# A change to a kernel

A Trainium2 kernel in Tile. Each change is traced through the code before it is run; then its result is given, and at the end why.

## The inputs

From the reference program:

~~~python
kernel_name = 'mk_decoder_preln_d2_seqx_r4_bdb4b0'
~~~

The reference program's inputs, by name, type and shape:

~~~text
x: float32 [32, 128, 256]
ctx_1024: float32 [32, 128, 256]
L0_attn_Wq: float32 [256, 256]
L0_attn_bq: float32 [256]
L0_attn_Wk: float32 [256, 256]
L0_attn_bk: float32 [256]
L0_attn_Wv: float32 [256, 256]
L0_attn_bv: float32 [256]
L0_xattn_W_Q: float32 [16, 256, 16]
L0_xattn_W_K: float32 [16, 256, 16]
L0_xattn_W_V: float32 [16, 256, 16]
L0_xattn_g_w: float32 [256, 256]
L0_xattn_g_b: float32 [256]
L0_xattn_out_w: float32 [256, 256]
L0_xattn_out_b: float32 [256]
L0_ffn_Wg: float32 [256, 8]
L0_ffn_W1: float32 [8, 256, 512]
L0_ffn_W2: float32 [8, 256, 512]
L0_ffn_W3: float32 [8, 512, 256]
L1_attn_omega_proj_w: float32 [2016, 256]
L1_attn_omega_proj_b: float32 [2016]
L1_attn_omega_out_w: float32 [256, 64]
L1_attn_omega_out_b: float32 [256]
L1_attn_vq_proj_in_w: float32 [64, 256]
L1_attn_vq_proj_in_b: float32 [64]
L1_attn_vq_proj_out_w: float32 [256, 64]
L1_attn_vq_proj_out_b: float32 [256]
L1_attn_codebook: float32 [64, 64]
L1_attn_omega_mix: float32 []
L1_attn_vq_mix: float32 []
L1_attn_norm_w: float32 [256]
L1_xattn_Wq: float32 [256, 256]
L1_xattn_bq: float32 [256]
L1_xattn_Wk: float32 [256, 16]
L1_xattn_bk: float32 [16]
L1_xattn_Wv: float32 [256, 16]
L1_xattn_bv: float32 [16]
L1_ffn_routing_W: float32 [8, 256]
L1_ffn_expert_bias: float32 [8]
L1_ffn_sW1: float32 [256, 128]
L1_ffn_sb1: float32 [128]
L1_ffn_sW2: float32 [128, 256]
L1_ffn_sb2: float32 [256]
L1_ffn_rW1: float32 [8, 256, 128]
L1_ffn_rb1: float32 [8, 128]
L1_ffn_rW2: float32 [8, 128, 256]
L1_ffn_rb2: float32 [8, 256]
~~~

## The kernel

This version passes the check below. Parts that the changes do not touch are left out, as marked.

~~~python
from contextlib import ExitStack
import concourse.bass as bass
from concourse import mybir
from concourse._compat import with_exitstack
from concourse.masks import make_identity
F32 = mybir.dt.float32
AF = mybir.ActivationFunctionType
ALU = mybir.AluOpType
AX = mybir.AxisListType
P = 128
B = 32
D = 256
NC = D // P
GB = 4
NG = B // GB
GT = GB * P
H = 16
HD = 16
E = 8
FF0 = 512
NF0 = FF0 // P
OM = 64
LN_EPS = 1e-5
GN_EPS = 1e-5
RMS_EPS = 1e-6
NORM_EPS = 1e-12
ROWS = dict(
    A_bq=(0, 256), B_gb=(256, 256), B_ob=(512, 256), E_bv=(768, 16), E_bq=(784, 256),
    F_eb=(1040, 8), F_sb2=(1048, 256), D_vib=(1304, 64), D_vob=(1368, 256),
)
N_ROWS = 1624
COLS = dict(A_bk=(0, 2), A_bv=(2, 2), E_bk=(4, 1), F_rb1=(5, 8), F_sb1=(13, 1))
N_COLS = 14
WB = dict(q=(0, 256), k=(256, 256), v=(512, 272), kr=(784, 128), g=(912, 256), o=(1168, 256))
N_WB = 1424
class K:
    def __init__(self, ctx, tc, ins, out):
        self.ctx, self.tc, self.nc, self.ins, self.out = ctx, tc, tc.nc, ins, out
        nc = self.nc
        self.const = const = ctx.enter_context(tc.tile_pool(name="const", bufs=1))
        self.ps = ctx.enter_context(
            tc.tile_pool(name="ps", bufs=4, space=bass.MemoryType.PSUM)
        )
        self.lnp = ctx.enter_context(tc.tile_pool(name="ln", bufs=2))
        self.n = 0
        self.x = [const.tile([P, GB, D], F32, name=f"x{g}", tag=f"x{g}") for g in range(NG)]
        self.load_x(0)
        self.rows = self.load("rows", [1, N_ROWS])
        self.cols = self.load("cols", [P, N_COLS])
        self.ident = const.tile([P, P], F32, name="ident", tag="ident")
        make_identity(nc, self.ident)
        self.ones = const.tile([1, P], F32, name="ones", tag="ones")
        nc.vector.memset(self.ones, 1.0)
        self.mhalf = const.tile([P, GB * H], F32, name="mhalf", tag="mhalf")
        nc.vector.memset(self.mhalf, -0.5)
        self.half = const.tile([P, GB * E], F32, name="half", tag="half")
        nc.vector.memset(self.half, 0.5)
        self.kp = [
            const.tile([P, GT], F32, name=f"kp{g}", tag=f"kp{g}") for g in range(NG)
        ]
        self.vp = [
            const.tile([P, GB, HD + 1], F32, name=f"vp{g}", tag=f"vp{g}") for g in range(NG)
        ]
        for t in self.vp:
            nc.gpsimd.memset(t[:, :, HD : HD + 1], 1.0)
    def load(self, name, shape):
        t = self.const.tile(shape, F32, name=f"w_{name}", tag=f"w_{name}")
        self.nc.sync.dma_start(out=t, in_=self.ins[name])
        return t
    def load_x(self, g):
        src = self.ins["x"].rearrange("b p d -> p b d")
        self.nc.sync.dma_start(out=self.x[g], in_=src[:, g * GB : (g + 1) * GB, :])
    def load_rest(self):
        for g in range(1, NG):
            self.load_x(g)
        self.wB = self.load("wB", [P, NC, N_WB])
        self.wg0 = self.load("wg0", [P, NC, E])
        self.tri = self.load("tri", [P, E, E])
        self.wE = self.load("wE", [P, NC, D])
        self.wr1 = self.load("wr1", [P, NC, E])
        self.rw1 = self.load("rw1", [P, E, NC, P])
        self.rw2 = self.load("rw2", [P, E, D])
        self.sw1 = self.load("sw1", [P, NC, P])
        self.sw2 = self.load("sw2", [P, D])
        self.rb2 = self.load("rb2", [E, D])
    def row(self, name):
        o, n = ROWS[name]
        return self.rows[0:1, o : o + n]
    def col(self, name, i=0):
        o = COLS[name][0] + i
        return self.cols[:, o : o + 1]
    def wb(self, name, c):
        o, n = WB[name]
        return self.wB[:, c, o : o + n]
    def bank(self, shape, tag="m"):
        self.n += 1
        return self.ps.tile(shape, F32, name=f"ps{self.n}", tag=tag)
    def rsqrt(self, out, in_, n):
        self.nc.gpsimd.tensor_tensor(out, in_, self.mhalf[: in_.shape[0], 0:n], ALU.pow)
    def bias_mm(self, out, name, m=P, stop=True):
        self.nc.tensor.matmul(out, lhsT=self.ones[0:1, 0:m], rhs=self.row(name), start=False, stop=stop)
    def project(self, out, xT, w, i, bias=None):
        for c in range(NC):
            self.nc.tensor.matmul(
                out, lhsT=xT[:, c, i * P : (i + 1) * P], rhs=w(c),
                start=c == 0, stop=c == NC - 1 and bias is None,
            )
        if bias is not None:
            self.bias_mm(out, bias)
    def layernorm(self, g, pool=None, name="h"):
        nc = self.nc
        x = self.x[g]
        st = self.lnp.tile([P, GB, 6], F32, name="ln_st")
        mv = self.lnp.tile([P, GB, 2], F32, name="ln_mv")
        ve = self.lnp.tile([P, GB], F32, name="ln_ve")
        rs = self.lnp.tile([P, GB], F32, name="ln_rs")
        h = (pool or self.lnp).tile([P, GB, D], F32, name=name)
        for i in range(GB):
            nc.vector.bn_stats(st[:, i, :], x[:, i, :])
            nc.vector.bn_aggr(mv[:, i, :], st[:, i, :])
        nc.vector.tensor_scalar_add(ve, mv[:, :, 1], LN_EPS)
        self.rsqrt(rs, ve, GB)
        for i in range(GB):
            nc.vector.tensor_scalar(
                h[:, i, :], x[:, i, :], mv[:, i, 0:1], rs[:, i : i + 1], ALU.subtract, ALU.mult
            )
        return h
    def transposed(self, out, h):
        nc = self.nc
        for c in range(NC):
            pt = self.bank([P, GB, P])
            for i in range(GB):
                nc.tensor.transpose(pt[:, i, :], h[:, i, c * P : (c + 1) * P], self.ident)
            to = out[:, c, :].rearrange("p (i t) -> p i t", i=GB)
            if c == 0:
                nc.scalar.copy(to, pt)
            else:
                nc.vector.tensor_copy(to, pt)
        return out
    def ranks(self, pool, v):
        nc = self.nc
        by_e = v.unsqueeze(3).to_broadcast([P, GB, E, E])
        by_j = v.unsqueeze(2).to_broadcast([P, GB, E, E])
        gt = pool.tile([P, GB, E, E], F32, name="rk_gt")
        eq = pool.tile([P, GB, E, E], F32, name="rk_eq")
        rank = pool.tile([P, GB, E], F32, name="rk")
        nc.vector.tensor_tensor(gt, by_j, by_e, ALU.is_gt)
        nc.vector.tensor_tensor(eq, by_j, by_e, ALU.is_equal)
        nc.vector.tensor_mul(eq, eq, self.tri.unsqueeze(1).to_broadcast([P, GB, E, E]))
        nc.vector.tensor_add(gt, gt, eq)
        nc.vector.tensor_reduce(rank, gt, AX.X, ALU.add)
        return rank
def stage_a(k):
    nc, tc = k.nc, k.tc
    with (
        tc.tile_pool(name="a1", bufs=1) as p1,
        tc.tile_pool(name="a2", bufs=2) as p2,
    ):
        wA = p1.tile([P, NC, 3 * D], F32, name="a_w")
        nc.scalar.dma_start(out=wA, in_=k.ins["wA"])
        k.load_rest()
        for g in range(NG):
            h = k.layernorm(g)
            hT = k.transposed(p2.tile([P, NC, GT], F32, name="a_hT"), h)
            soft = {}
            for what, w0 in (("k", D), ("v", 2 * D)):
                e = p2.tile([P, NC, GB, P], F32, name=f"a_e{what}")
                rs = p2.tile([P, NC, GB], F32, name=f"a_rs{what}")
                mx = p2.tile([P, NC, GB], F32, name=f"a_mx{what}")
                sm = p2.tile([P, NC, GB], F32, name=f"a_sm{what}")
# ... lines 171 to 189 left out
            eq = p2.tile([P, GB, D], F32, name="a_eq")
            mq = p2.tile([P, GB], F32, name="a_mq")
            sq = p2.tile([P, GB], F32, name="a_sq")
            rq = p2.tile([P, GB], F32, name="a_rq")
# ... lines 194 to 205 left out
            qT = p2.tile([P, NC, GB, P], F32, name="a_qT")
            for c in range(NC):
# ... lines 208 to 213 left out
                nc.gpsimd.tensor_tensor(
                    ev[:, c], ev[:, c], rv[:, c, :].unsqueeze(2).to_broadcast([P, GB, P]), ALU.mult
                )
            v = p2.tile([P, GB, D], F32, name="a_v")
            for i2 in range(GB // 2):
                pt = k.bank([P, 2, D])
                for u in range(2):
                    for c in range(NC):
                        nc.tensor.transpose(
                            pt[:, u, c * P : (c + 1) * P], ev[:, c, 2 * i2 + u, :], k.ident
                        )
                nc.scalar.copy(v[:, 2 * i2 : 2 * i2 + 2, :], pt)
            pa = k.bank([P, GB, P])
            for i in range(GB):
# ... lines 228 to 232 left out
            at = p2.tile([P, GB, P], F32, name="a_at")
            nc.scalar.copy(at, pa)
            for i2 in range(GB // 2):
                po = k.bank([P, 2, D])
                for u in range(2):
                    i = 2 * i2 + u
                    nc.tensor.matmul(po[:, u, :], lhsT=at[:, i, :], rhs=v[:, i, :], start=True, stop=True)
                for u in range(2):
                    i = 2 * i2 + u
                    nc.vector.scalar_tensor_tensor(
                        k.x[g][:, i, :], po[:, u, :], rq[:, i : i + 1], k.x[g][:, i, :],
                        ALU.mult, ALU.add,
                    )
def stage_b(k):
    nc, tc = k.nc, k.tc
    with (
        tc.tile_pool(name="b1", bufs=1) as p1,
        tc.tile_pool(name="b2", bufs=2) as p2,
    ):
        trig = p1.tile([P, 2, 2 * D], F32, name="b_trig")
        nc.sync.dma_start(out=trig, in_=k.ins["trig"])
        decay = p1.tile([P, 4, 4, P], F32, name="b_decay")
        nc.sync.dma_start(out=decay, in_=k.ins["decay"])
        cos, sin = trig[:, 0, :], trig[:, 1, :]
        sin2 = sin.rearrange("p (m two) -> p m two", two=2)
        pads = []
        for i in range(2):
            t = p1.tile([P, 2 * H, 2 * HD], F32, name=f"b_pad{i}")
            nc.gpsimd.memset(t, 0.0)
            pads.append(t)
        src = k.ins["ctx"].rearrange("b p d -> p b d")
        for g in range(NG):
            cg = p2.tile([P, GB, D], F32, name="b_c")
            nc.sync.dma_start(out=cg, in_=src[:, g * GB : (g + 1) * GB, :])
            cT = k.transposed(p2.tile([P, NC, GT], F32, name="b_cT"), cg)
            h = k.layernorm(g)
            hT = k.transposed(p2.tile([P, NC, GT], F32, name="b_hT"), h)
            pk = k.bank([P, GT])
            for c in range(NC):
                nc.tensor.matmul(pk, lhsT=k.wb("kr", c), rhs=cT[:, c, :], start=c == 0, stop=c == NC - 1)
            nc.scalar.activation(k.kp[g], pk, AF.Identity, bias=k.col("E_bk"))
            cen = p2.tile([P, GB, H, HD], F32, name="b_cen")
            gate = p2.tile([P, GB, D], F32, name="b_gate")
            for i in range(GB):
                pqk = k.bank([P, 2 * D])
                k.project(pqk[:, 0:D], hT, lambda c: k.wb("q", c), i)
                k.project(pqk[:, D : 2 * D], cT, lambda c: k.wb("k", c), i)
                pv = k.bank([P, D + HD])
                for c in range(NC):
                    nc.tensor.matmul(
                        pv, lhsT=cT[:, c, i * P : (i + 1) * P], rhs=k.wb("v", c), start=c == 0, stop=False
                    )
                k.bias_mm(pv[:, D : D + HD], "E_bv")
                v = p2.tile([P, D], F32, name="b_v")
                nc.scalar.copy(v, pv[:, 0:D])
                nc.scalar.copy(k.vp[g][:, i, 0:HD], pv[:, D : D + HD])
                ra = p2.tile([P, 2 * D], F32, name="b_ra")
                rb = p2.tile([P, 2 * D], F32, name="b_rb")
# ... lines 291 to 303 left out
                qkT = p2.tile([P, 2, 4, P], F32, name="b_qkT")
# ... lines 305 to 311 left out
                sim = p2.tile([P, 4, 4, P], F32, name="b_sim")
                for r in range(4):
                    rows = slice(32 * r, 32 * r + HD)
                    psim = k.bank([P, 4, P], "s")
                    for j in range(4):
# ... lines 317 to 319 left out
                        )
                    nc.vector.tensor_mul(sim[:, r], psim, decay[:, r])
                pr = k.bank([P, H, HD])
                for hh in range(H):
                    nc.tensor.matmul(
                        pr[:, hh, :], lhsT=sim[:, hh % 4, hh // 4, :], rhs=v[:, hh * HD : (hh + 1) * HD],
                        start=True, stop=True,
                    )
                mu = p2.tile([P, H], F32, name="b_mu")
                nc.vector.tensor_reduce(mu, pr, AX.X, ALU.add)
                nc.vector.tensor_scalar_mul(mu, mu, 1.0 / HD)
                nc.vector.tensor_sub(cen[:, i], pr, mu.unsqueeze(2).to_broadcast([P, H, HD]))
                pg = k.bank([P, D])
                k.project(pg, hT, lambda c: k.wb("g", c), i, "B_gb")
                nc.scalar.activation(gate[:, i, :], pg, AF.Silu)
            cen3 = cen.rearrange("p i h d -> p (i h) d")
            sq = p1.tile([P, GB * H, HD], F32, name="b_sq")
            nc.gpsimd.tensor_tensor(sq, cen3, cen3, ALU.mult)
            var = p2.tile([P, GB * H], F32, name="b_var")
            nc.vector.tensor_reduce(var, sq, AX.X, ALU.add)
            nc.vector.tensor_scalar(var, var, 1.0 / HD, GN_EPS, ALU.mult, ALU.add)
            rs = p2.tile([P, GB * H], F32, name="b_rs")
            k.rsqrt(rs, var, GB * H)
            nc.vector.tensor_mul(cen3, cen3, rs.unsqueeze(2).to_broadcast([P, GB * H, HD]))
            nc.gpsimd.tensor_tensor(gate, gate, cen.rearrange("p i h d -> p i (h d)"), ALU.mult)
            rT = k.transposed(p2.tile([P, NC, GT], F32, name="b_rT"), gate)
            for i2 in range(GB // 2):
                po = k.bank([P, 2, D])
                for u in range(2):
                    k.project(po[:, u, :], rT, lambda c: k.wb("o", c), 2 * i2 + u, "B_ob")
                xs = k.x[g][:, 2 * i2 : 2 * i2 + 2, :]
                nc.vector.tensor_add(xs, po, xs)
def stage_c(k):
    nc, tc = k.nc, k.tc
    with (
        tc.tile_pool(name="c1", bufs=1) as p1,
        tc.tile_pool(name="cw", bufs=2) as pw,
        tc.tile_pool(name="c2", bufs=2) as p2,
        tc.tile_pool(name="c3", bufs=3) as p3,
    ):
        hTs, ws = [], []
        for g in range(NG):
            h = k.layernorm(g)
            hT = k.transposed(p1.tile([P, NC, GT], F32, name=f"c_hT{g}"), h)
            hTs.append(hT)
            pl = k.bank([P, GB, E])
            for i in range(GB):
                k.project(pl[:, i, :], hT, lambda c: k.wg0[:, c, :], i)
            lg = p2.tile([P, GB, E], F32, name="c_lg")
            nc.vector.tensor_copy(lg, pl)
            rank = k.ranks(p2, lg)
            sel, top = [], []
            for n in range(2):
                s = p2.tile([P, GB, E], F32, name=f"c_sel{n}")
                nc.vector.tensor_single_scalar(s, rank, float(n), ALU.is_equal)
                m = p2.tile([P, GB, E], F32, name=f"c_m{n}")
                nc.vector.tensor_mul(m, s, lg)
                t = p2.tile([P, GB], F32, name=f"c_top{n}")
                nc.vector.tensor_reduce(t, m, AX.X, ALU.add)
                sel.append(s)
                top.append(t)
            ex = p2.tile([P, GB], F32, name="c_ex")
            nc.vector.tensor_sub(ex, top[1], top[0])
            nc.scalar.activation(ex, ex, AF.Exp)
            p = p2.tile([P, GB], F32, name="c_p")
            nc.vector.tensor_scalar_add(p, ex, 1.0)
            nc.vector.reciprocal(p, p)
            q = p2.tile([P, GB], F32, name="c_q")
            nc.vector.tensor_mul(q, ex, p)
            w = p1.tile([P, GB, E], F32, name=f"c_w{g}")
            nc.vector.tensor_mul(w, sel[0], p.unsqueeze(2).to_broadcast([P, GB, E]))
            nc.vector.tensor_mul(sel[1], sel[1], q.unsqueeze(2).to_broadcast([P, GB, E]))
            nc.vector.tensor_add(w, w, sel[1])
            ws.append(w)
        for e in range(E):
            w12 = pw.tile([P, 2, NC, FF0], F32, name="c_w12")
            nc.sync.dma_start(out=w12, in_=k.ins["w12"][e])
            w3 = pw.tile([P, NF0, D], F32, name="c_w3")
            nc.scalar.dma_start(out=w3, in_=k.ins["w3"][e])
            for g in range(NG):
                hid = p2.tile([P, NF0, GT], F32, name="c_hid")
                for f in range(NF0):
                    pu = [k.bank([P, GT], "s") for _ in range(2)]
                    for n in range(2):
                        for c in range(NC):
                            nc.tensor.matmul(
                                pu[n], lhsT=w12[:, n, c, f * P : (f + 1) * P], rhs=hTs[g][:, c, :],
                                start=c == 0, stop=c == NC - 1,
                            )
                    su = p3.tile([P, GT], F32, name="c_su")
                    nc.scalar.activation(su, pu[0], AF.Silu)
                    nc.vector.tensor_mul(hid[:, f, :], pu[1], su)
                for i2 in range(GB // 2):
                    py = k.bank([P, 2, D])
                    for u in range(2):
                        i = 2 * i2 + u
                        for f in range(NF0):
                            nc.tensor.matmul(
                                py[:, u, :], lhsT=hid[:, f, i * P : (i + 1) * P], rhs=w3[:, f, :],
                                start=f == 0, stop=f == NF0 - 1,
                            )
                    for u in range(2):
                        i = 2 * i2 + u
                        xs = k.x[g][:, i, :]
                        nc.vector.scalar_tensor_tensor(
                            xs, py[:, u, :], ws[g][:, i, e : e + 1], xs, ALU.mult, ALU.add
                        )
def stage_d(k):
    nc, tc = k.nc, k.tc
    NE = OM * OM
    with (
        tc.tile_pool(name="d1", bufs=1) as p1,
        ExitStack() as late,
    ):
        names = dict(vin=[P, NC, OM], vout=[OM, D], code=[OM, OM], wout=[OM, D], mix=[P, 2], normw=[P, D],
                     ob=[OM, D], oba=[OM, 2, OM], iota=[B, OM])
        w = {}
        for name, shape in names.items():
            w[name] = p1.tile(shape, F32, name=f"d_{name}")
            nc.scalar.dma_start(out=w[name], in_=k.ins[name])
        mean = p1.tile([P, 1], F32, name="d_mean")
        nc.vector.memset(mean, 1.0 / P)
        hm = p1.tile([P, NC, B], F32, name="d_hm")
        hmn = p1.tile([P, NC, B], F32, name="d_hmn")
        om = p1.tile([OM, B, OM], F32, name="d_om")
        ys = []
        with tc.tile_pool(name="dw", bufs=1) as pw:
            wu = pw.tile([P, NC, OM, OM], F32, name="d_wu")
            for c in range(NC):
                nc.sync.dma_start(out=wu[:, c], in_=k.ins["wu"][:, c])
            phm = k.bank([P, NC, B])
            for g in range(NG):
                y = k.layernorm(g, p1, f"d_y{g}")
                ys.append(y)
                for i in range(GB):
                    for c in range(NC):
                        b = g * GB + i
                        nc.tensor.matmul(
                            phm[:, c, b : b + 1], lhsT=y[:, i, c * P : (c + 1) * P], rhs=mean,
                            start=True, stop=True,
                        )
            nc.vector.tensor_copy(hm, phm)
            nc.vector.tensor_scalar_mul(hmn, hm, -1.0)
            ba = p1.tile([OM, OM], F32, name="d_ba")
            nc.vector.tensor_sub(ba, w["oba"][:, 0, :], w["oba"][:, 1, :])
            NJ = 512 // B
# ... lines 466 to 482 left out
        p2 = late.enter_context(tc.tile_pool(name="d2", bufs=2))
        G = p1.tile([OM, B, OM], F32, name="d_G")
        NB = 8
        for b8 in range(B // NB):
# ... lines 487 to 491 left out
            m2 = p2.tile([OM, NB, OM], F32, name="d_m2")
# ... lines 493 to 504 left out
        def normalized(v, n, name):
            sq = p1.tile([n, OM], F32, name=f"d_sq{name}")
            ss = p1.tile([n, 1], F32, name=f"d_ss{name}")
            nc.scalar.activation(sq, v, AF.Square, accum_out=ss)
            nc.gpsimd.tensor_tensor(ss, ss, k.half[0:n, 0:1], ALU.pow)
            nc.vector.tensor_scalar_max(ss, ss, NORM_EPS)
            nc.vector.reciprocal(ss, ss)
            vn = p1.tile([n, OM], F32, name=f"d_vn{name}")
            nc.vector.tensor_scalar_mul(vn, v, ss)
            return vn
        def flipped(v, n, name):
            pt = k.bank([OM, n])
            nc.tensor.transpose(pt, v, k.ident[0:n, 0:n])
            t = p1.tile([OM, n], F32, name=f"d_t{name}")
            nc.vector.tensor_copy(t, pt)
            return t
# ... lines 521 to 524 left out
        vi = p1.tile([B, OM], F32, name="d_vi")
# ... lines 526 to 530 left out
        sc = p1.tile([B, OM], F32, name="d_sc")
        nc.vector.tensor_copy(sc, psc)
        best = p1.tile([B, 1], F32, name="d_best")
        nc.vector.tensor_reduce(best, sc, AX.X, ALU.max)
        nc.vector.tensor_scalar(sc, sc, best, -float(OM), ALU.is_equal, ALU.mult)
        nc.vector.tensor_add(sc, sc, w["iota"])
# ... lines 537 to 541 left out
        vo = p1.tile([B, OM], F32, name="d_vo")
# ... lines 543 to 548 left out
        add = p1.tile([OM, D], F32, name="d_add")
# ... lines 550 to 555 left out
        for g in range(NG):
# ... lines 557 to 560 left out
            xh = p2.tile([OM, GB, P], F32, name="d_xh")
# ... lines 562 to 565 left out
            xr = p2.tile([OM, GB, P], F32, name="d_xr")
            nc.scalar.copy(xr, px)
            pick = p2.tile([OM, GB, P], F32, name="d_pick")
# ... lines 569 to 571 left out
            o = p2.tile([P, GB, D], F32, name="d_o")
            ss = p2.tile([P, GB], F32, name="d_ss")
            rs = p2.tile([P, GB], F32, name="d_rs")
            for i2 in range(GB // 2):
# ... lines 576 to 582 left out
                for u in range(2):
                    i = 2 * i2 + u
                    sq = p2.tile([P, D], F32, name="d_sqo")
# ... lines 586 to 593 left out
def stage_e(k):
    nc, tc = k.nc, k.tc
    with (
        tc.tile_pool(name="e1", bufs=1) as p1,
        tc.tile_pool(name="e2", bufs=2) as p2,
    ):
        pads = []
        for i in range(2):
            t = p1.tile([P, H, 2 * HD], F32, name=f"e_pad{i}")
            nc.gpsimd.memset(t, 0.0)
            pads.append(t)
        for g in range(NG):
            h = k.layernorm(g)
            hT = k.transposed(p2.tile([P, NC, GT], F32, name="e_hT"), h)
            for i in range(GB):
# ... lines 609 to 614 left out
                def turned(name):
                    pt = k.bank([P, 4, P])
                    for j in range(4):
                        nc.tensor.transpose(pt[:, j, :], flat[:, j * P : (j + 1) * P], k.ident)
                    t = p2.tile([P, 4, P], F32, name=name)
                    nc.scalar.copy(t, pt)
                    return t
# ... lines 622 to 632 left out
                e = p2.tile([P, H, P], F32, name="e_e")
# ... lines 634 to 645 left out
                rc = p2.tile([P, H], F32, name="e_rc")
                nc.vector.reciprocal(rc, po[:, :, HD])
                t = p2.tile([P, H, HD], F32, name="e_t")
# ... lines 649 to 651 left out
def stage_f(k):
    nc, tc = k.nc, k.tc
    with (
        tc.tile_pool(name="f1", bufs=1) as p1,
        tc.tile_pool(name="f2", bufs=2) as p2,
        tc.tile_pool(name="f3", bufs=3) as p3,
    ):
        hTs, cfs = [], []
        for g in range(NG):
            h = k.layernorm(g)
            hT = k.transposed(p1.tile([P, NC, GT], F32, name=f"f_hT{g}"), h)
# ... lines 663 to 666 left out
            lg = p2.tile([P, GB, E], F32, name="f_lg")
            nc.vector.tensor_copy(lg, pl)
            ex = p2.tile([P, GB, E], F32, name="f_ex")
            nc.vector.scalar_tensor_tensor(ex, lg, -1.0, lg, ALU.mult, ALU.min)
            nc.scalar.activation(ex, ex, AF.Exp)
            z = p2.tile([P, GB, E], F32, name="f_z")
# ... lines 673 to 675 left out
            z2 = p2.tile([P, GB, E], F32, name="f_z2")
            nc.vector.tensor_mul(z2, z, z)
            s = p2.tile([P, GB, E], F32, name="f_s")
# ... lines 679 to 684 left out
            act = p2.tile([P, GB, E], F32, name="f_act")
# ... lines 686 to 689 left out
            cf = p1.tile([P, GB, E], F32, name=f"f_cf{g}")
            nc.vector.scalar_tensor_tensor(cf, rank, 2.0, act, ALU.is_lt, ALU.mult)
            cfs.append(cf)
        for g in range(NG):
            def hidden(w, bias):
                ph = k.bank([P, GT], "s")
                for c in range(NC):
                    nc.tensor.matmul(ph, lhsT=w(c), rhs=hTs[g][:, c, :], start=c == 0, stop=c == NC - 1)
                hid = p3.tile([P, GT], F32, name="f_hid")
                nc.scalar.activation(hid, ph, AF.Silu, bias=bias)
                return hid
# ... lines 701 to 704 left out
            cfT = p2.tile([E, GB, P], F32, name="f_cfT")
# ... lines 706 to 717 left out
            for e in range(E):
                hid = hidden(lambda c: k.rw1[:, e, c, :], k.col("F_rb1", e))
                for i2 in range(GB // 2):
# ... lines 721 to 727 left out
                    for u in range(2):
                        i = 2 * i2 + u
                        xs = k.x[g][:, i, :]
                        nc.vector.scalar_tensor_tensor(
                            xs, py[:, u, :], cfs[g][:, i, e : e + 1], xs, ALU.mult, ALU.add
                        )
            store(k, g)
def store(k, g):
    to = k.out.rearrange("b p d -> p b d")
    k.nc.sync.dma_start(out=to[:, g * GB : (g + 1) * GB, :], in_=k.x[g])
STAGES = (stage_a, stage_b, stage_c, stage_d, stage_e, stage_f)
@with_exitstack
def kernel_body(ctx: ExitStack, tc, ins, out):
    k = K(ctx, tc, ins, out)
    for stage in STAGES:
        stage(k)
def constants():
    import numpy as np
    L = P
    base = (np.arange(0, HD, 2) + 0.4 * HD) / (1.4 * HD)
    power = (np.arange(-(L // 2), L - L // 2) / 512.0)[:, None]
    scale = base[None, :] ** power
    half = HD // 2
    ang = np.arange(L)[:, None] * (1.0 / 10000.0 ** (np.arange(half) / half))[None, :]
    sin, cos = np.sin(ang), np.cos(ang)
    sign = np.array([-1.0, 1.0])
    trig = np.empty((L, 2, 2, H, half, 2))
    for n, s in enumerate((scale, 1.0 / scale)):
        trig[:, 0, n] = (cos * s)[:, None, :, None]
        trig[:, 1, n] = (sin * s)[:, None, :, None] * sign
    gammas = 1.0 - np.exp(np.linspace(np.log(1.0 / 32.0), np.log(1.0 / 512.0), H))
    dist = np.arange(L)[None, :] - np.arange(L)[:, None]
    decay = np.where(dist >= 0, gammas[:, None, None] ** np.maximum(dist, 0), 0.0)
    decay = decay.reshape(4, 4, L, L).transpose(2, 1, 0, 3)
    tri = np.broadcast_to(np.tri(E, k=-1), (P, E, E))
    iota = np.broadcast_to(np.arange(OM), (B, OM))
    out = dict(trig=trig.reshape(L, 2, 2 * D), decay=decay, tri=tri, iota=iota)
    return {n: np.ascontiguousarray(a, np.float32) for n, a in out.items()}
def layout(inputs):
    import numpy as np
    a = {n: np.asarray(v) for n, v in inputs.items()}
    def chunks(w):
        return w.reshape(NC, P, -1).transpose(1, 0, 2)
    heads = lambda w: w.transpose(1, 0, 2).reshape(D, H * HD)
    rep_w = np.zeros((D, 4, 2 * HD), np.float32)
    rep_w[:, :, :HD] = a["L1_xattn_Wk"][:, None, :]
    rep_b = np.zeros((4, 2 * HD), np.float32)
    rep_b[:, :HD] = a["L1_xattn_bk"]
    rep_b[:, HD] = 1.0
    up_r, up_c = np.triu_indices(OM, k=1)
    wu = np.zeros((D, OM, OM), np.float32)
    wu[:, up_r, up_c] = a["L1_attn_omega_proj_w"].T
    bu = np.zeros((OM, OM), np.float32)
    bu[up_r, up_c] = a["L1_attn_omega_proj_b"]
    rows = np.concatenate([
        a["L0_attn_bq"], a["L0_xattn_g_b"], a["L0_xattn_out_b"], a["L1_xattn_bv"], a["L1_xattn_bq"],
        a["L1_ffn_expert_bias"], a["L1_ffn_sb2"], a["L1_attn_vq_proj_in_b"], a["L1_attn_vq_proj_out_b"],
    ])[None, :]
    cols = np.concatenate([
        a["L0_attn_bk"].reshape(NC, P).T, a["L0_attn_bv"].reshape(NC, P).T, rep_b.reshape(P, 1),
        a["L1_ffn_rb1"].T, a["L1_ffn_sb1"].reshape(P, 1),
    ], axis=1)
    w12 = np.stack([a["L0_ffn_W1"], a["L0_ffn_W2"]], axis=1)
    out = dict(
        x=a["x"], ctx=a["ctx_1024"], rows=rows, cols=cols,
        wA=chunks(np.concatenate([a["L0_attn_Wq"].T, a["L0_attn_Wk"].T, a["L0_attn_Wv"].T], axis=1)),
        wB=chunks(np.concatenate([
            heads(a["L0_xattn_W_Q"]), heads(a["L0_xattn_W_K"]), heads(a["L0_xattn_W_V"]), a["L1_xattn_Wv"],
            rep_w.reshape(D, P), a["L0_xattn_g_w"].T, a["L0_xattn_out_w"].T,
        ], axis=1)),
        wg0=chunks(a["L0_ffn_Wg"]),
        w12=w12.reshape(E, 2, NC, P, FF0).transpose(0, 3, 1, 2, 4),
        w3=a["L0_ffn_W3"].reshape(E, NF0, P, D).transpose(0, 2, 1, 3),
        wu=wu.reshape(NC, P, OM, OM).transpose(1, 0, 2, 3),
        oba=np.stack([bu, bu.T], axis=1),
        vin=chunks(a["L1_attn_vq_proj_in_w"].T), vout=a["L1_attn_vq_proj_out_w"].T,
        code=a["L1_attn_codebook"], wout=a["L1_attn_omega_out_w"].T,
        ob=np.broadcast_to(a["L1_attn_omega_out_b"], (OM, D)),
        normw=np.broadcast_to(a["L1_attn_norm_w"], (P, D)),
        mix=np.broadcast_to(np.stack([a["L1_attn_omega_mix"], a["L1_attn_vq_mix"]]).reshape(1, 2), (P, 2)),
        wE=chunks(a["L1_xattn_Wq"]),
        wr1=chunks(a["L1_ffn_routing_W"].T),
        rw1=a["L1_ffn_rW1"].reshape(E, NC, P, P).transpose(2, 0, 1, 3),
        rw2=a["L1_ffn_rW2"].transpose(1, 0, 2),
        sw1=chunks(a["L1_ffn_sW1"]), sw2=a["L1_ffn_sW2"], rb2=a["L1_ffn_rb2"],
    )
    out.update(constants())
    return {n: np.ascontiguousarray(v) for n, v in out.items()}
def kernel(**inputs):
    import concourse.bacc as _bacc
    import concourse.tile as _tile
    from concourse.bass_utils import run_bass_kernel_spmd as _run
    nc = _bacc.Bacc("TRN2", target_bir_lowering=False, num_devices=1)
    arrays, args = {}, {}
    for name, a in layout(inputs).items():
        arrays[f"in_{name}_dram"] = a
        args[name] = nc.dram_tensor(
            f"in_{name}_dram", a.shape, mybir.dt.from_np(a.dtype), kind="ExternalInput"
        ).ap()
    out = nc.dram_tensor("out_0_dram", (B, P, D), F32, kind="ExternalOutput").ap()
    with _tile.TileContext(nc) as tc:
        kernel_body(tc, args, out)
    r = _run(nc, [arrays], core_ids=[0])
    return r.results[0]["out_0_dram"]
~~~

## The check

Each version is built for the chip and then run in the instruction-level simulator with its race detector on. The run must end, and the outputs must be finite and agree with the reference within bounds. A version can fail by a data race, a semaphore race, a deadlock, NaN or inf, wrong values, a read of memory that it has not written, or a refusal by the build. The simulator fills memory that was never written with NaN and refuses most reads of bytes that still belong to an earlier tile. Tile gives a tile its slot at its first write; tiles of one tag take their slots in the order in which the code first writes them, while other ready work may be reordered; a deadlock over slots is found when the kernel is built.

## Change 1, to the kernel above

~~~diff
--- before.py
+++ after.py
@@ -4,6 +4,7 @@
 from concourse._compat import with_exitstack
 from concourse.masks import make_identity
 F32 = mybir.dt.float32
+I32 = mybir.dt.int32
 AF = mybir.ActivationFunctionType
 ALU = mybir.AluOpType
 AX = mybir.AxisListType
@@ -20,6 +21,10 @@
 FF0 = 512
 NF0 = FF0 // P
 OM = 64
+NBLK = 2 * B + E - 1
+NX = 2 * NC * FF0 + NF0 * D
+NREG = 24
+REGION = (B + 1) * P
 LN_EPS = 1e-5
 GN_EPS = 1e-5
 RMS_EPS = 1e-6
@@ -28,7 +33,7 @@
     A_bq=(0, 256), B_gb=(256, 256), B_ob=(512, 256), E_bv=(768, 16), E_bq=(784, 256),
     F_eb=(1040, 8), F_sb2=(1048, 256), D_vib=(1304, 64), D_vob=(1368, 256),
 )
-N_ROWS = 1624
+N_ROWS1, N_ROWS = 784, 1624
 COLS = dict(A_bk=(0, 2), A_bv=(2, 2), E_bk=(4, 1), F_rb1=(5, 8), F_sb1=(13, 1))
 N_COLS = 14
 WB = dict(q=(0, 256), k=(256, 256), v=(512, 272), kr=(784, 128), g=(912, 256), o=(1168, 256))
@@ -45,7 +50,7 @@
         self.n = 0
         self.x = [const.tile([P, GB, D], F32, name=f"x{g}", tag=f"x{g}") for g in range(NG)]
         self.load_x(0)
-        self.rows = self.load("rows", [1, N_ROWS])
+        self.rows = self.load("rows", [1, N_ROWS1])
         self.cols = self.load("cols", [P, N_COLS])
         self.ident = const.tile([P, P], F32, name="ident", tag="ident")
         make_identity(nc, self.ident)
@@ -73,9 +78,11 @@
     def load_rest(self):
         for g in range(1, NG):
             self.load_x(g)
-        self.wB = self.load("wB", [P, NC, N_WB])
         self.wg0 = self.load("wg0", [P, NC, E])
         self.tri = self.load("tri", [P, E, E])
+    def load_late(self):
+        self.const = self.ctx.enter_context(self.tc.tile_pool(name="late", bufs=1))
+        self.rows2 = self.load("rows2", [1, N_ROWS - N_ROWS1])
         self.wE = self.load("wE", [P, NC, D])
         self.wr1 = self.load("wr1", [P, NC, E])
         self.rw1 = self.load("rw1", [P, E, NC, P])
@@ -85,7 +92,9 @@
         self.rb2 = self.load("rb2", [E, D])
     def row(self, name):
         o, n = ROWS[name]
-        return self.rows[0:1, o : o + n]
+        if o < N_ROWS1:
+            return self.rows[0:1, o : o + n]
+        return self.rows2[0:1, o - N_ROWS1 : o - N_ROWS1 + n]
     def col(self, name, i=0):
         o = COLS[name][0] + i
         return self.cols[:, o : o + 1]
@@ -249,6 +258,8 @@
         tc.tile_pool(name="b1", bufs=1) as p1,
         tc.tile_pool(name="b2", bufs=2) as p2,
     ):
+        k.wB = p1.tile([P, NC, N_WB], F32, name="b_w")
+        nc.sync.dma_start(out=k.wB, in_=k.ins["wB"])
         trig = p1.tile([P, 2, 2 * D], F32, name="b_trig")
         nc.sync.dma_start(out=trig, in_=k.ins["trig"])
         decay = p1.tile([P, 4, 4, P], F32, name="b_decay")
@@ -353,79 +364,195 @@
     nc, tc = k.nc, k.tc
     with (
         tc.tile_pool(name="c1", bufs=1) as p1,
-        tc.tile_pool(name="cw", bufs=2) as pw,
         tc.tile_pool(name="c2", bufs=2) as p2,
         tc.tile_pool(name="c3", bufs=3) as p3,
+        tc.tile_pool(name="cd", bufs=1, space=bass.MemoryType.DRAM) as pd,
     ):
-        hTs, ws = [], []
+        wx = p1.tile([P, E, NX], F32, name="c_wx")
+        for e in range(E):
+            nc.sync.dma_start(out=wx[:, e, :], in_=k.ins["wx"][e])
+        tri = p1.tile([P, P], F32, name="c_tri")
+        nc.sync.dma_start(out=tri, in_=k.ins["before"])
+        ones = p1.tile([P, P], F32, name="c_ones")
+        nc.vector.memset(ones, 1.0)
+        consts = p1.tile([P, E + NBLK + B + 1], F32, name="c_consts")
+        nc.sync.dma_start(out=consts, in_=k.ins["cconst"])
+        region, blocks, last = consts[:, 0:E], consts[:, E : E + NBLK], consts[:, E + NBLK :]
+        xs = pd.tile([E * REGION, D], F32, name="c_xs")
+        ys = pd.tile([NBLK * P, D], F32, name="c_ys")
+        zero = p1.tile([P, D], F32, name="c_zero")
+        cum = p1.tile([P, B + 1, E], F32, name="c_cum")
+        nc.vector.memset(cum[:, 0, :], 0.0)
+        sel = [p1.tile([P, B, E], F32, name=f"c_sel{n}") for n in range(2)]
+        pos = [p1.tile([P, B], F32, name=f"c_pos{n}") for n in range(2)]
+        wt = [p1.tile([P, B], F32, name=f"c_wt{n}") for n in range(2)]
         for g in range(NG):
+            gs = slice(g * GB, (g + 1) * GB)
             h = k.layernorm(g)
-            hT = k.transposed(p1.tile([P, NC, GT], F32, name=f"c_hT{g}"), h)
-            hTs.append(hT)
+            hT = k.transposed(p2.tile([P, NC, GT], F32, name="c_hT"), h)
             pl = k.bank([P, GB, E])
             for i in range(GB):
                 k.project(pl[:, i, :], hT, lambda c: k.wg0[:, c, :], i)
             lg = p2.tile([P, GB, E], F32, name="c_lg")
             nc.vector.tensor_copy(lg, pl)
             rank = k.ranks(p2, lg)
-            sel, top = [], []
+            top = []
             for n in range(2):
-                s = p2.tile([P, GB, E], F32, name=f"c_sel{n}")
-                nc.vector.tensor_single_scalar(s, rank, float(n), ALU.is_equal)
+                nc.vector.tensor_single_scalar(sel[n][:, gs, :], rank, float(n), ALU.is_equal)
                 m = p2.tile([P, GB, E], F32, name=f"c_m{n}")
-                nc.vector.tensor_mul(m, s, lg)
+                nc.vector.tensor_mul(m, sel[n][:, gs, :], lg)
                 t = p2.tile([P, GB], F32, name=f"c_top{n}")
                 nc.vector.tensor_reduce(t, m, AX.X, ALU.add)
-                sel.append(s)
                 top.append(t)
             ex = p2.tile([P, GB], F32, name="c_ex")
             nc.vector.tensor_sub(ex, top[1], top[0])
             nc.scalar.activation(ex, ex, AF.Exp)
             p = p2.tile([P, GB], F32, name="c_p")
             nc.vector.tensor_scalar_add(p, ex, 1.0)
-            nc.vector.reciprocal(p, p)
-            q = p2.tile([P, GB], F32, name="c_q")
-            nc.vector.tensor_mul(q, ex, p)
-            w = p1.tile([P, GB, E], F32, name=f"c_w{g}")
-            nc.vector.tensor_mul(w, sel[0], p.unsqueeze(2).to_broadcast([P, GB, E]))
-            nc.vector.tensor_mul(sel[1], sel[1], q.unsqueeze(2).to_broadcast([P, GB, E]))
-            nc.vector.tensor_add(w, w, sel[1])
-            ws.append(w)
+            nc.vector.reciprocal(wt[0][:, gs], p)
+            nc.vector.tensor_mul(wt[1][:, gs], ex, wt[0][:, gs])
+            both = p2.tile([P, GB, E], F32, name="c_both")
+            nc.vector.tensor_add(both, sel[0][:, gs, :], sel[1][:, gs, :])
+            for i in range(GB):
+                b = g * GB + i
+                nc.vector.tensor_add(cum[:, b + 1, :], cum[:, b, :], both[:, i, :])
+            pp = k.bank([P, GB, E])
+            nc.tensor.matmul(pp, lhsT=tri, rhs=both, start=True, stop=False)
+            nc.tensor.matmul(pp, lhsT=ones, rhs=cum[:, gs, :], start=False, stop=True)
+            at = p2.tile([P, GB, E], F32, name="c_at")
+            nc.vector.tensor_add(at, pp, region.unsqueeze(1).to_broadcast([P, GB, E]))
+            for n in range(2):
+                m = p2.tile([P, GB, E], F32, name=f"c_m{n}")
+                nc.vector.tensor_mul(m, sel[n][:, gs, :], at)
+                nc.vector.tensor_reduce(pos[n][:, gs], m, AX.X, ALU.add)
+                row = p2.tile([P, GB], I32, name=f"c_row{n}")
+                nc.vector.tensor_copy(row, pos[n][:, gs])
+                for i in range(GB):
+                    nc.gpsimd.indirect_dma_start(
+                        out=xs, out_offset=bass.IndirectOffsetOnAxis(ap=row[:, i : i + 1], axis=0),
+                        in_=h[:, i, :], in_offset=None,
+                    )
+        pn = k.bank([P, E])
+        nc.tensor.matmul(pn, lhsT=ones, rhs=cum[:, B, :], start=True, stop=True)
+        need = p1.tile([P, E, B], F32, name="c_need")
+        nc.vector.tensor_tensor(
+            need, pn.unsqueeze(2).to_broadcast([P, E, B]),
+            last[:, 0:B].unsqueeze(1).to_broadcast([P, E, B]), ALU.is_gt,
+        )
+        nb = p1.tile([P, E], F32, name="c_nb")
+        nc.vector.tensor_reduce(nb, need, AX.X, ALU.add)
+        end = p1.tile([P, E], F32, name="c_end")
+        nc.vector.tensor_copy(end[:, 0:1], nb[:, 0:1])
+        for e in range(1, E):
+            nc.vector.tensor_add(end[:, e : e + 1], end[:, e - 1 : e], nb[:, e : e + 1])
+        count = p1.tile([P, E], F32, name="c_count")
+        nc.vector.tensor_copy(count, pn)
+        nc.vector.memset(zero, 0.0)
+        fill = p1.tile([P, E], F32, name="c_fill")
+        nc.vector.tensor_add(fill, count, region)
+        nc.vector.tensor_scalar_add(fill, fill, last[:, B : B + 1])
+        filli = p1.tile([P, E], I32, name="c_filli")
+        nc.vector.tensor_copy(filli, fill)
         for e in range(E):
-            w12 = pw.tile([P, 2, NC, FF0], F32, name="c_w12")
-            nc.sync.dma_start(out=w12, in_=k.ins["w12"][e])
-            w3 = pw.tile([P, NF0, D], F32, name="c_w3")
-            nc.scalar.dma_start(out=w3, in_=k.ins["w3"][e])
-            for g in range(NG):
-                hid = p2.tile([P, NF0, GT], F32, name="c_hid")
+            nc.gpsimd.indirect_dma_start(
+                out=xs, out_offset=bass.IndirectOffsetOnAxis(ap=filli[:, e : e + 1], axis=0),
+                in_=zero, in_offset=None,
+            )
+        M = E - 1
+        done = p1.tile([P, NBLK, M], F32, name="c_done")
+        nc.vector.tensor_tensor(
+            done, end[:, 0:M].unsqueeze(1).to_broadcast([P, NBLK, M]),
+            blocks.unsqueeze(2).to_broadcast([P, NBLK, M]), ALU.is_le,
+        )
+        be = p1.tile([P, NBLK], F32, name="c_be")
+        nc.vector.tensor_reduce(be, done, AX.X, ALU.add)
+        picked = p1.tile([P, NBLK, M], F32, name="c_picked")
+        nc.vector.tensor_mul(picked, done, nb[:, 0:M].unsqueeze(1).to_broadcast([P, NBLK, M]))
+        br = p1.tile([P, NBLK], F32, name="c_br")
+        nc.vector.tensor_reduce(br, picked, AX.X, ALU.add)
+        nc.vector.tensor_sub(br, blocks, br)
+        step = p1.tile([P, M], F32, name="c_step")
+        nc.vector.tensor_sub(step, count[:, 1:E], count[:, 0:M])
+        nc.vector.tensor_mul(done, done, step.unsqueeze(1).to_broadcast([P, NBLK, M]))
+        bc = p1.tile([P, NBLK], F32, name="c_bc")
+        nc.vector.tensor_reduce(bc, done, AX.X, ALU.add)
+        nc.vector.tensor_scalar_add(bc, bc, count[:, 0:1])
+        nc.vector.scalar_tensor_tensor(br, br, float(P), bc, ALU.mult, ALU.min)
+        nc.vector.scalar_tensor_tensor(br, be, float(REGION), br, ALU.mult, ALU.add)
+        bei = p1.tile([P, NBLK], I32, name="c_bei")
+        nc.vector.tensor_copy(bei, be)
+        bri = p1.tile([P, NBLK], I32, name="c_bri")
+        nc.vector.tensor_copy(bri, br)
+        off = p1.tile([P, E], F32, name="c_off")
+        nc.vector.tensor_sub(off, end, nb)
+        nc.vector.scalar_tensor_tensor(off, off, float(P), region, ALU.mult, ALU.subtract)
+        back = []
+        for n in range(2):
+            nc.vector.tensor_mul(sel[n], sel[n], off.unsqueeze(1).to_broadcast([P, B, E]))
+            t = p1.tile([P, B], F32, name=f"c_t{n}")
+            nc.vector.tensor_reduce(t, sel[n], AX.X, ALU.add)
+            nc.vector.tensor_add(t, t, pos[n])
+            i32 = p1.tile([P, B], I32, name=f"c_back{n}")
+            nc.vector.tensor_copy(i32, t)
+            back.append(i32)
+        why = "counts of tokens, held to the table's range by min and max on the chip"
+        for b0 in range(0, NBLK, NREG):
+            n = min(NREG, NBLK - b0)
+            _, es = nc.values_load_multi_w_load_instructions(
+                bei[0:1, b0 : b0 + n], engines=[mybir.EngineType.PE], min_val=0, max_val=E - 1,
+                skip_runtime_bounds_check_because=why,
+            )
+            _, rs = nc.values_load_multi_w_load_instructions(
+                bri[0:1, b0 : b0 + n], engines=[mybir.EngineType.SP], min_val=0, max_val=E * REGION - P,
+                skip_runtime_bounds_check_because=why,
+            )
+            for j in range(n):
+                blk = b0 + j
+                xb = p3.tile([P, D], F32, name="c_xb")
+                nc.sync.dma_start(out=xb, in_=xs[bass.ds(rs[j], P), :])
+                pt = k.bank([P, NC, P])
+                for c in range(NC):
+                    nc.tensor.transpose(pt[:, c, :], xb[:, c * P : (c + 1) * P], k.ident)
+                xT = p3.tile([P, NC, P], F32, name="c_xT", bufs=2)
+                nc.scalar.copy(xT, pt)
+                pu = [k.bank([P, FF0], "s") for _ in range(2)]
+                for u in range(2):
+                    for c in range(NC):
+                        o = (2 * c + u) * FF0
+                        nc.tensor.matmul(
+                            pu[u], lhsT=xT[:, c, :], rhs=wx[:, bass.ds(es[j], 1), o : o + FF0].rearrange("p n f -> p (n f)"),
+                            start=c == 0, stop=c == NC - 1,
+                        )
+                su = p3.tile([P, FF0], F32, name="c_su", bufs=2)
+                nc.scalar.activation(su, pu[0], AF.Silu)
+                nc.vector.tensor_mul(su, pu[1], su)
+                ph = k.bank([P, NF0, P])
                 for f in range(NF0):
-                    pu = [k.bank([P, GT], "s") for _ in range(2)]
-                    for n in range(2):
-                        for c in range(NC):
-                            nc.tensor.matmul(
-                                pu[n], lhsT=w12[:, n, c, f * P : (f + 1) * P], rhs=hTs[g][:, c, :],
-                                start=c == 0, stop=c == NC - 1,
-                            )
-                    su = p3.tile([P, GT], F32, name="c_su")
-                    nc.scalar.activation(su, pu[0], AF.Silu)
-                    nc.vector.tensor_mul(hid[:, f, :], pu[1], su)
-                for i2 in range(GB // 2):
-                    py = k.bank([P, 2, D])
-                    for u in range(2):
-                        i = 2 * i2 + u
-                        for f in range(NF0):
-                            nc.tensor.matmul(
-                                py[:, u, :], lhsT=hid[:, f, i * P : (i + 1) * P], rhs=w3[:, f, :],
-                                start=f == 0, stop=f == NF0 - 1,
-                            )
-                    for u in range(2):
-                        i = 2 * i2 + u
-                        xs = k.x[g][:, i, :]
-                        nc.vector.scalar_tensor_tensor(
-                            xs, py[:, u, :], ws[g][:, i, e : e + 1], xs, ALU.mult, ALU.add
-                        )
+                    nc.tensor.transpose(ph[:, f, :], su[:, f * P : (f + 1) * P], k.ident)
+                hid = p3.tile([P, NF0, P], F32, name="c_hid", bufs=2)
+                nc.vector.tensor_copy(hid, ph)
+                py = k.bank([P, D])
+                for f in range(NF0):
+                    o = 2 * NC * FF0 + f * D
+                    nc.tensor.matmul(
+                        py, lhsT=hid[:, f, :], rhs=wx[:, bass.ds(es[j], 1), o : o + D].rearrange("p n f -> p (n f)"),
+                        start=f == 0, stop=f == NF0 - 1,
+                    )
+                yb = p3.tile([P, D], F32, name="c_yb", bufs=2)
+                nc.scalar.copy(yb, py)
+                nc.sync.dma_start(out=ys[blk * P : (blk + 1) * P, :], in_=yb)
+        for b in range(B):
+            for n in range(2):
+                yg = p3.tile([P, D], F32, name=f"c_yg{n}")
+                nc.gpsimd.indirect_dma_start(
+                    out=yg, out_offset=None,
+                    in_=ys, in_offset=bass.IndirectOffsetOnAxis(ap=back[n][:, b : b + 1], axis=0),
+                )
+                x = k.x[b // GB][:, b % GB, :]
+                nc.vector.scalar_tensor_tensor(x, yg, wt[n][:, b : b + 1], x, ALU.mult, ALU.add)
 def stage_d(k):
     nc, tc = k.nc, k.tc
+    k.load_late()
     NE = OM * OM
     with (
         tc.tile_pool(name="d1", bufs=1) as p1,
@@ -761,7 +888,10 @@
     decay = decay.reshape(4, 4, L, L).transpose(2, 1, 0, 3)
     tri = np.broadcast_to(np.tri(E, k=-1), (P, E, E))
     iota = np.broadcast_to(np.arange(OM), (B, OM))
-    out = dict(trig=trig.reshape(L, 2, 2 * D), decay=decay, tri=tri, iota=iota)
+    before = np.triu(np.ones((P, P)), k=1)
+    cconst = np.concatenate([np.arange(E) * REGION, np.arange(NBLK), np.arange(B) * P])
+    cconst = np.concatenate([np.broadcast_to(cconst, (P, cconst.size)), np.arange(P)[:, None]], axis=1)
+    out = dict(before=before, cconst=cconst, trig=trig.reshape(L, 2, 2 * D), decay=decay, tri=tri, iota=iota)
     return {n: np.ascontiguousarray(a, np.float32) for n, a in out.items()}
 def layout(inputs):
     import numpy as np
@@ -789,15 +919,17 @@
     ], axis=1)
     w12 = np.stack([a["L0_ffn_W1"], a["L0_ffn_W2"]], axis=1)
     out = dict(
-        x=a["x"], ctx=a["ctx_1024"], rows=rows, cols=cols,
+        x=a["x"], ctx=a["ctx_1024"], rows=rows[:, :N_ROWS1], rows2=rows[:, N_ROWS1:], cols=cols,
         wA=chunks(np.concatenate([a["L0_attn_Wq"].T, a["L0_attn_Wk"].T, a["L0_attn_Wv"].T], axis=1)),
         wB=chunks(np.concatenate([
             heads(a["L0_xattn_W_Q"]), heads(a["L0_xattn_W_K"]), heads(a["L0_xattn_W_V"]), a["L1_xattn_Wv"],
             rep_w.reshape(D, P), a["L0_xattn_g_w"].T, a["L0_xattn_out_w"].T,
         ], axis=1)),
         wg0=chunks(a["L0_ffn_Wg"]),
-        w12=w12.reshape(E, 2, NC, P, FF0).transpose(0, 3, 1, 2, 4),
-        w3=a["L0_ffn_W3"].reshape(E, NF0, P, D).transpose(0, 2, 1, 3),
+        wx=np.concatenate([
+            w12.reshape(E, 2, NC, P, FF0).transpose(0, 3, 2, 1, 4).reshape(E, P, -1),
+            a["L0_ffn_W3"].reshape(E, NF0, P, D).transpose(0, 2, 1, 3).reshape(E, P, -1),
+        ], axis=2),
         wu=wu.reshape(NC, P, OM, OM).transpose(1, 0, 2, 3),
         oba=np.stack([bu, bu.T], axis=1),
         vin=chunks(a["L1_attn_vq_proj_in_w"].T), vout=a["L1_attn_vq_proj_out_w"].T,
~~~

### Trace

**Step 1. The diff, hunk by hunk.**
- Constants: `I32`, `NBLK = 2 * B + E - 1` = 71, `NX` = 2·2·512 + 4·256 = 3072, `NREG` = 24, `REGION` = 33·128 = 4224, `N_ROWS1` = 784.
- `__init__`: `rows` shrinks to 784 columns.
- `load_rest` keeps `wg0` and `tri`. `load_late` opens pool "late", loads `rows2`, and takes over the stage E and F weights.
- `row` picks between `rows` and `rows2`.
- Stage B loads `k.wB` into its own pool.
- Stage C becomes a sort by expert: scatter to DRAM tile `xs`, 71 blocks with register-selected weights, results to DRAM tile `ys`, then a gather.
- Stage D calls `load_late` first.
- Host: `before`, `cconst`, `rows2` and `wx` replace `w12` and `w3`.

**Step 2. Do the moved weights exist before their first read?** `A_bq`, `B_gb`, `B_ob` and `E_bv` start at 0, 256, 512 and 768; the last ends at 784, inside `rows`. `E_bq` starts at 784 and becomes column 0 of `rows2`, whose width is 840. `D_vib` becomes 520. The printed users in stages B and C only need `rows`. `k.wB` is written by the DMA at the top of stage B, before the printed `k.wb` reads. The bodies of stages A, B, D, E and F are partly left out; the names in `WB` match stage B's printed work. "late" is opened before `d1` and lives in the kernel's ExitStack, so it nests correctly.

**Step 3. Does stage C fit in SBUF?** Bytes per partition, padded to 32.
- const: x 32768, rows 3136, cols 64, ident and ones 1024, mhalf 256, half 128, kp 16384, vp 8·288 = 2304, wg0 64, tri 256: 56384.
- ln: (96+32+32+32+4096)·2 = 8576. Running total 64960.
- c1: wx 8·3072·4 = 98304; tri, ones, consts 1472; zero 1024; cum 1056; sel 2048; pos and wt 512; need 1024; nb, end, count, fill, filli 160; done and picked 4032; be, br, bc, bei, bri 1440; step and off 64; t and back 512: 111648.
- c2: hT 4096, lg 128, gt and eq 2048, rk 128, m 256, top 64, ex and p 64, both and at 256, row 64 = 7104, doubled 14208.
- c3: xb 3072, xT 2048, su 4096, hid 4096, yb 2048, yg 6144: 21504.

The sum is 212320. The Trainium skill gives about 208 KiB usable after the descriptor carveout, which is 212992. It fits with 672 bytes to spare, provided that limit is exact and the tile-level `bufs=2` overrides hold.

**Step 4. PSUM.** Tags "m" and "s" have four slots each, eight banks. `pu` is 512 fp32, one bank. `pt` is 1 KiB, `ph` 2 KiB, `py` 1 KiB, and `pp` and `pn` are small. In `pp`, the first matmul has start, the second accumulates over the same columns, with no other group between. In `py` and `pu` the chains are complete too. Per block "m" is first written in the order pt, ph, py, and each is copied out by work that needs no later bank, so there is no slot cycle.

**Step 5. Are the scatter rows right?** `before` is `np.triu(k=1)`, so `tri[p', p]` is 1 for p' < p, and `lhsT=tri` gives the count at lower partitions. `ones` with `cum[:, gs, :]` adds all earlier batches: for g = 0, i = 0 that is the zeroed `cum[:, 0]`; for b = 31 it is `cum[:, 31]`. Then `region` adds e·4224. `sel[n]` picks the one expert. A token's two experts differ, so no row is written twice within or across DMAs. All values are integers below 33792, exact in fp32 and in the copy to I32.

**Step 6. Can a block read unwritten DRAM rows?** `need` counts thresholds b·128 below the count, so `nb` is ceil(count/128). The fill writes rows count to count+127 of every region. For a real block r, count > 128r, so rows up to 128r+127 are tokens or zeros. For a surplus block `be` is 7 and `br` is min(128r, count[7]), hence at worst rows count[7] to count[7]+127, all zeroed. An expert with count 0 has its rows 0 to 127 zeroed as well. The largest count is 4096, so the last filled row is 4223 in a region of 4224. The start is at most 7·4224 + 4096 = 33664, equal to the stated `max_val`.

**Step 7. Is the block table right?** `done` is 1 for e < 7 with end[e] <= blk; `end` does not fall, so it is a prefix and its sum is the expert. `picked` sums the earlier block counts, and `step` telescopes from `count[:, 0:1]` to count[be]. With 8192 assignments the blocks needed are at most 64 + 7 = 71. `cconst` has 8+71+32 broadcast columns and one partition column: 112, as in `consts`. `last[:, B : B + 1]` is that partition column.

**Step 8. Does the return index match?** `off` = (end − nb)·128 − region; added to `pos` it gives 128·first_block + index. Block r wrote `ys` rows 128·(first+r) on, from source rows 128r. These match. `sel` is overwritten only after its earlier readers, which Tile orders by access history.

**Step 9. Weights.** The transpose to (E, P, NC, 2, FF0) puts (c, u) at (2c+u)·512, as in `o = (2 * c + u) * FF0`; W3 begins at 2048 = `2 * NC * FF0`. Transposed hidden chunks multiply `w3` chunk f. `su` is Silu of u = 0 times u = 1, as before. `wt[0]` is 1/(1+ex) and `wt[1]` is ex times that, as before.

**Step 10. Is DRAM traffic ordered?** The Trainium skill says DMAs on one queue are not ordered on completion, so semaphores must do it. `xs` and `ys` are pool tiles: scatters name the whole `xs`, the block loads slice it with a register, the gathers name the whole `ys`. Tile tracks accesses to tiles and generates all semaphores; whole-tile operands overlap every slice. A fault would need a register slice to be tracked too narrowly, which no printed line shows.

**Step 11. Operand legality and registers.** GpSimd gets DMAs only, with SBUF or DRAM operands. `need` has one PSUM input and one SBUF input. Partition steps stay in dim 0 of `wx[:, bass.ds(es[j], 1), ...]`. Registers come in batches of 24, 24 and 23 on PE and SP. A schedule that hoists later batches would raise register pressure; the Trainium skill does not say how many registers exist, so this stays a residual risk with no shown fault.

**Step 12. Weighing.** The indexing, fill, block bound and weight layout all close. The remaining exposure is at the build: a few hundred spare bytes and register pressure. The riskiest new access is `xs[bass.ds(rs[j], P), :]`, closed by the `filli` scatter of `zero` and the `ALU.min` with `bc`. The forecast is a pass.

Verdict before the run: it passes the check (chance of passing: 70 in 100).

### Result

The version passed the check.

## Why change 1 passed

A near version produced NaN or inf:

~~~text
NonfiniteError: c_xs_4753 has 11520 nan elements, 35.15625%
~~~

From that version to this one (the hunks that bear on the fault; 5 others are left out):

~~~diff
--- before.py
+++ after.py
@@ -25,4 +25,5 @@
 NX = 2 * NC * FF0 + NF0 * D
 NREG = 24
+REGION = (B + 1) * P
 LN_EPS = 1e-5
 GN_EPS = 1e-5
@@ -372,9 +376,10 @@
         ones = p1.tile([P, P], F32, name="c_ones")
         nc.vector.memset(ones, 1.0)
-        consts = p1.tile([P, E + 2 * NBLK], F32, name="c_consts")
+        consts = p1.tile([P, E + NBLK + B + 1], F32, name="c_consts")
         nc.sync.dma_start(out=consts, in_=k.ins["cconst"])
         region, blocks, last = consts[:, 0:E], consts[:, E : E + NBLK], consts[:, E + NBLK :]
-        xs = pd.tile([E * B * P, D], F32, name="c_xs")
+        xs = pd.tile([E * REGION, D], F32, name="c_xs")
         ys = pd.tile([NBLK * P, D], F32, name="c_ys")
+        zero = p1.tile([P, D], F32, name="c_zero")
         cum = p1.tile([P, B + 1, E], F32, name="c_cum")
         nc.vector.memset(cum[:, 0, :], 0.0)
@@ -441,18 +446,38 @@
         for e in range(1, E):
             nc.vector.tensor_add(end[:, e : e + 1], end[:, e - 1 : e], nb[:, e : e + 1])
-        done = p1.tile([P, NBLK, E], F32, name="c_done")
+        count = p1.tile([P, E], F32, name="c_count")
+        nc.vector.tensor_copy(count, pn)
+        nc.vector.memset(zero, 0.0)
+        fill = p1.tile([P, E], F32, name="c_fill")
+        nc.vector.tensor_add(fill, count, region)
+        nc.vector.tensor_scalar_add(fill, fill, last[:, B : B + 1])
+        filli = p1.tile([P, E], I32, name="c_filli")
+        nc.vector.tensor_copy(filli, fill)
+        for e in range(E):
+            nc.gpsimd.indirect_dma_start(
+                out=xs, out_offset=bass.IndirectOffsetOnAxis(ap=filli[:, e : e + 1], axis=0),
+                in_=zero, in_offset=None,
+            )
+        M = E - 1
+        done = p1.tile([P, NBLK, M], F32, name="c_done")
         nc.vector.tensor_tensor(
-            done, end.unsqueeze(1).to_broadcast([P, NBLK, E]),
-            blocks.unsqueeze(2).to_broadcast([P, NBLK, E]), ALU.is_le,
+            done, end[:, 0:M].unsqueeze(1).to_broadcast([P, NBLK, M]),
+            blocks.unsqueeze(2).to_broadcast([P, NBLK, M]), ALU.is_le,
         )
         be = p1.tile([P, NBLK], F32, name="c_be")
         nc.vector.tensor_reduce(be, done, AX.X, ALU.add)
-        nc.vector.tensor_scalar_min(be, be, float(E - 1))
-        nc.vector.tensor_mul(done, done, nb.unsqueeze(1).to_broadcast([P, NBLK, E]))
+        picked = p1.tile([P, NBLK, M], F32, name="c_picked")
+        nc.vector.tensor_mul(picked, done, nb[:, 0:M].unsqueeze(1).to_broadcast([P, NBLK, M]))
         br = p1.tile([P, NBLK], F32, name="c_br")
-        nc.vector.tensor_reduce(br, done, AX.X, ALU.add)
+        nc.vector.tensor_reduce(br, picked, AX.X, ALU.add)
         nc.vector.tensor_sub(br, blocks, br)
-        nc.vector.tensor_scalar(br, br, 0.0, float(B - 1), ALU.max, ALU.min)
-        nc.vector.scalar_tensor_tensor(br, be, float(B), br, ALU.mult, ALU.add)
+        step = p1.tile([P, M], F32, name="c_step")
+        nc.vector.tensor_sub(step, count[:, 1:E], count[:, 0:M])
+        nc.vector.tensor_mul(done, done, step.unsqueeze(1).to_broadcast([P, NBLK, M]))
+        bc = p1.tile([P, NBLK], F32, name="c_bc")
+        nc.vector.tensor_reduce(bc, done, AX.X, ALU.add)
+        nc.vector.tensor_scalar_add(bc, bc, count[:, 0:1])
+        nc.vector.scalar_tensor_tensor(br, br, float(P), bc, ALU.mult, ALU.min)
+        nc.vector.scalar_tensor_tensor(br, be, float(REGION), br, ALU.mult, ALU.add)
         bei = p1.tile([P, NBLK], I32, name="c_bei")
         nc.vector.tensor_copy(bei, be)
@@ -471,5 +496,4 @@
             nc.vector.tensor_copy(i32, t)
             back.append(i32)
-        xrows = xs.rearrange("(n p) d -> n p d", p=P)
         why = "counts of tokens, held to the table's range by min and max on the chip"
         for b0 in range(0, NBLK, NREG):
@@ -480,5 +504,5 @@
             )
             _, rs = nc.values_load_multi_w_load_instructions(
-                bri[0:1, b0 : b0 + n], engines=[mybir.EngineType.SP], min_val=0, max_val=E * B - 1,
+                bri[0:1, b0 : b0 + n], engines=[mybir.EngineType.SP], min_val=0, max_val=E * REGION - P,
                 skip_runtime_bounds_check_because=why,
             )
@@ -486,5 +510,5 @@
                 blk = b0 + j
                 xb = p3.tile([P, D], F32, name="c_xb")
-                nc.sync.dma_start(out=xb, in_=xrows[bass.ds(rs[j], 1), :, :].rearrange("n p d -> p (n d)"))
+                nc.sync.dma_start(out=xb, in_=xs[bass.ds(rs[j], P), :])
                 pt = k.bank([P, NC, P])
                 for c in range(NC):
@@ -866,6 +890,6 @@
     iota = np.broadcast_to(np.arange(OM), (B, OM))
     before = np.triu(np.ones((P, P)), k=1)
-    cconst = np.concatenate([np.arange(E) * B * P, np.arange(NBLK), np.arange(NBLK) * P])
-    cconst = np.broadcast_to(cconst, (P, cconst.size))
+    cconst = np.concatenate([np.arange(E) * REGION, np.arange(NBLK), np.arange(B) * P])
+    cconst = np.concatenate([np.broadcast_to(cconst, (P, cconst.size)), np.arange(P)[:, None]], axis=1)
     out = dict(before=before, cconst=cconst, trig=trig.reshape(L, 2, 2 * D), decay=decay, tri=tri, iota=iota)
     return {n: np.ascontiguousarray(a, np.float32) for n, a in out.items()}
~~~

The place most likely to break is the load of 128 consecutive rows from the DRAM tile `xs`, because an expert's token count is rarely a multiple of 128.

In the near version, nothing printed wrote the tail rows. Its message counts 11520 NaN elements as 35.15625%, so the access holds 32768 elements: one block of 128 rows by 256. That is 45 rows unwritten and 83 written. Likely the reader was the block load from `xs`; the message names only the tile.

Here each region gains 128 rows (`REGION = (B + 1) * P`). For each expert a scatter of `zero` at `filli` writes rows count to count+127. A real block starts at 128r below count, so all its rows are tokens or zeros. Surplus blocks are held by `bc` and `ALU.min` to expert 7's count, where the zeros begin.

The rule comes from the check: the simulator fills memory that was never written with NaN. The code supplies the writes.

The trace in hindsight. The forecast was right, and step 6 decided it: the zero fill covers every tail, and the highest start, 7·4224 + 4096 = 33664, equals `max_val`. One false phrase is in step 11, "GpSimd gets DMAs only": stage C calls `k.layernorm`, whose `rsqrt` issues `nc.gpsimd.tensor_tensor` with `ALU.pow`; its operands are SBUF, so legality stands.

The sum in step 3 recounts to 212320, a few hundred bytes under the limit of about 208 KiB. Step 10 leaned on an assumption that register slices of `xs` are tracked. The pass settles, for the checker, space, registers and that ordering. The chip was not run.

To carry over. When tokens are sorted into fixed 128-row blocks in DRAM, check that every row of each partial, empty-expert and surplus block is written before the block load, and that the padded region still bounds the highest start.
